# A change to a kernel

A Trainium2 kernel in raw Bass. Each change is traced through the code before it is run; then its result is given, and at the end why.

## The inputs

From the reference program:

~~~python
kernel_name = 'mk_flamingo_gated_d1_seqx_r2_9a6f6f'
~~~

The reference program's inputs, by name, type and shape:

~~~text
x: float32 [4, 1024, 1024]
ctx_1024: float32 [4, 1024, 512]
g_xattn: float32 [1]
g_ffn: float32 [1]
L0_xattn_in_proj_w: float32 [1024, 512]
L0_xattn_conv_w: float32 [1024, 1, 4]
L0_xattn_conv_b: float32 [1024]
L0_xattn_x_proj_w: float32 [64, 1024]
L0_xattn_dt_proj_w: float32 [1024, 32]
L0_xattn_dt_proj_b: float32 [1024]
L0_xattn_A_log: float32 [1024, 16]
L0_xattn_D: float32 [1024]
L0_ffn_router_w: float32 [1024, 16]
L0_ffn_router_b: float32 [16]
L0_ffn_expert_w: float32 [1024, 1024]
L0_ffn_expert_b: float32 [1024]
~~~

## The kernel

This version passes the check below. Parts that the changes do not touch are left out, as marked.

~~~python
from contextlib import ExitStack
import numpy as np
import concourse.bass as bass
from concourse import mybir
ALU = mybir.AluOpType
ACT = mybir.ActivationFunctionType
AX = mybir.AxisListType
F32 = mybir.dt.float32
U32 = mybir.dt.uint32
P = 128
B, L, D = 4, 1024, 1024
DM = 512
KC = DM // P
E = D // P
NS = 16
R = 32
TAPS = 4
HB = 2
T = L // HB
TT = T // P
NC = B * HB
NX = 16
TOPK = B * L // NX
EPS = 1e-5
GN = 2
GQ = NS // GN
G = E * GQ
NST = 4
BITS = 30
HALO = TAPS - 1
IN_SLOT = [s - G for s in (1, 4, 8, 11, 14, 18, 21, 25)]
XIN_SLOT = [s + 7 for s in IN_SLOT]
CONV_SLOT = [s + 8 for s in IN_SLOT]
SILU_SLOT, XP_SLOT, LOW_SLOT = [37 - G], [s - G for s in (38, 39, 40, 41)], [47 - G]
DTP_SLOT = [GQ * e - 16 for e in range(E)]
SP_SLOT = [GQ * e - 9 for e in range(E)]
REST_SLOT = [s + 1 for s in SP_SLOT]
DT_SLOT = [s + 2 for s in SP_SLOT]
DIAG_SLOT = [GQ * e + 4 for e in range(E)]
SKIP_SLOT = [GQ * e + 7 for e in range(E)]
SZ_SLOT = [9, 41]
Y_SLOT = [s + 4 for s in SKIP_SLOT]
YT_SLOT = [17, 22] + [s + 1 for s in Y_SLOT[2:]]
RES_SLOT = [s + 7 for s in YT_SLOT]
LN2_SLOT = [80 + 14 * t for t in range(TT)]
RS_SLOT = [s + 1 for s in LN2_SLOT]
XF_SLOT = [s + 6 for s in LN2_SLOT]
XFP_SLOT = [s + 7 * f + 1 for s in XF_SLOT for f in range(2)]
XFT_SLOT = [s + 6 for s in XFP_SLOT]
LG_SLOT = [s + 1 for s in XFT_SLOT]
SMI_SLOT, EXP_SLOT, SMO_SLOT = [LG_SLOT[-1] + 4], [LG_SLOT[-1] + 9], [LG_SLOT[-1] + 10]
def at(slots, g, began):
    return [(i, s // G) for i, s in enumerate(slots) if s % G == g and s // G <= began]
def n(b, o, K, k):
    return b * (HB * K) + (o * K + k)
def wait(eng, sem, value):
    if not (isinstance(value, int) and value <= 0):
        eng.wait_ge(sem, value)
def mamba_moe(nc, x, ctxT, g_xattn, g_ffn, winT, conv_w, conv_b, xpT, dtpT, dt_b, a_log, dvec,
              router_w, router_b, expert_w, expert_b, consts, row_masks, out):
    with ExitStack() as ctx:
        def sb(name, shape, dt=F32):
            return ctx.enter_context(nc.sbuf_tensor(name, shape, dt))
        def bank(name):
            return ctx.enter_context(nc.psum_tensor(name, [P, 512], F32))
        def sem(name):
            return ctx.enter_context(nc.semaphore(name))
        bc_dram = nc.dram_tensor("bc_scratch", [NC + 1, 2 * NS, T], F32, kind="Internal").ap()
        x2_dram = nc.dram_tensor("x2_scratch", [NC, P, TT, D], F32, kind="Internal").ap()
        xfT_dram = nc.dram_tensor("xfT_scratch", [NC, TT, P, E * P], F32, kind="Internal").ap()
# ... lines 71 to 88 left out
        mhalf = sb("mhalf", [P, B, E])
        ctx_sb = sb("ctx_sb", [P, KC, T])
        xt = sb("xt", [P, TT, D])
        sz = sb("sz", [P, E // 2, T])
        xin = [sb(f"xin{i}", [P, HALO + T]) for i in range(2)]
        halo = sb("halo", [P, E, HALO])
        u = [sb(f"u{i}", [P, E, T]) for i in range(2)]
        sp3 = sb("sp3", [P, 3, T])
        dt = [sb(f"dt{i}", [P, T]) for i in range(2)]
        dtu = [sb(f"dtu{i}", [P, T]) for i in range(2)]
        y = sb("y", [P, T])
        xpr = sb("xpr", [2 * R, T])
        bbc = sb("bbc", [P, NS, T])
        cbc = sb("cbc", [P, NS, T])
        decay = [sb(f"decay{i}", [P, GN, T]) for i in range(NST)]
        states = [sb(f"states{i}", [P, GN, T]) for i in range(NST)]
        carry = sb("carry", [P, E, NS])
        xr = [sb(f"xr{i}", [P, D]) for i in range(2)]
        xfT = sb("xfT", [P, E // 2, P])
        stats = [sb(f"stats{i}", [P, TT, 2, 6]) for i in range(2)]
        mv1 = sb("mv1", [P, B, E, 2])
        ve1 = sb("ve1", [P, B, E])
        ln1 = sb("ln1", [P, B, 2, E])
        cur = sb("cur", [P, 2, E])
        mv2 = sb("mv2", [P, TT, 2])
# ... lines 114 to 116 left out
        nb2 = sb("nb2", [P, TT])
        lg = sb("lg", [P, TT, NX])
        mx = sb("mx", [P, TT])
        sm = sb("sm", [P, TT])
        rc = sb("rc", [P, TT])
        S_tok = sb("S_tok", [P, TT, NC, NX])
        small = sb("small", [P, 16])
        bits = sb("bits", [P, 4], U32)
        coef = sb("coef", [P, TT, NC])
        pA = [bank("pA0"), bank("pA1")]
        pD = bank("pD")
        pY = [bank("pY0"), bank("pY1")]
        pT = bank("pT")
        pF = bank("pF")
        pL = bank("pL")
        s_w = sem("weights_in")
        s_c = sem("constants_ready")
        s_ctx = sem("context_in")
        s_dtp = [sem("dtp0_in"), sem("dtp1_in")]
        s_win = [sem("win0_in"), sem("win1_in")]
        s_x = sem("x_in")
        s_bcw = sem("bc_written")
        s_bcq = [sem(f"bc{q}_in") for q in range(GQ)]
        s_x2w = sem("x2_written")
        s_xfw = sem("xfT_written")
# ... lines 142 to 154 left out
        s_sp = sem("softplus_pieces")
# ... lines 156 to 178 left out
        s_pc = sem("dt_chain")
        s_dt = sem("dt_ready")
        s_hc = sem("states_times_c")
        s_x2 = sem("x2_ready")
        s_srt = sem("scores_turned")
        s_b = sem("search_step")
        s_cnt = sem("counts_summed")
        s_sel = sem("selection_step")
        s_sp2 = sem("selection_sums")
        s_mask = sem("masks_in")
        s_big = sem("expert_matrix_in")
        s_lx = [sem(f"xfT_in{t}") for t in range(TT)]
        s_l2 = [sem(f"x2_in{t}") for t in range(TT)]
        s_mm = sem("expert_product")
        s_o1 = sem("product_biased")
        s_o = sem("tile_done")
        s_out = [sem(f"out{t}_written") for t in range(TT)]
        block = ctx.enter_context(nc.Block())
        NW = 11
        EXP_LN = "natural_log_exp_and_others"
        def state_of(o, g):
            return states[g % NST]
        stage = [t[:].rearrange("p s t -> p (s t)") for t in decay]
        x_rows = x.rearrange("(b h) t d -> b (h t) d", h=HB)
        def eT(e):
            return slice(e * P, (e + 1) * P)
        ebias = cbc[:, 0:2, :].rearrange("p a t -> p (a t)")
        masks = cbc[:, 2, 0:2 * P + NC]
        same_expert = masks[:, 0:P]
        earlier = masks[:, P:2 * P]
        seg_of = masks[:, 2 * P:2 * P + NC]
        lt = [sz[:, 2 * i:2 * i + 2, :].rearrange("p a t -> p (a t)") for i in range(2)] + [xr[0][:], xr[1][:]]
        x2t = [xt[:, t, :] for t in range(TT)]
        ot = [u[1][:, 2 * t:2 * t + 2, :].rearrange("p a t -> p (a t)") for t in range(TT)]
        pC = [(pA[0], pA[1]), (pY[0], pY[1]), (pT, pF), (pD, pL)]
        wexp = bbc[:].rearrange("p (k a) t -> p k (a t)", k=E)
        srt = decay[0][:, 0, :]
        junk = decay[0][:, 1, :]
        gtm = decay[1][:, 0, :]
        eqm = decay[1][:, 1, :]
        cum = states[0][:, 0, :]
        sele = states[0][:, 1, :]
        ones = states[1][:, 0, :]
        @block.sync
        def _(sp):
            def w(dst, src):
                sp.dma_start(dst, src).then_inc(s_w, 16)
            def load_ctx(b, o):
                wait(sp, s_in, n(b, o, E, 0))
                sp.dma_start(ctx_sb[:], ctxT[b * HB + o]).then_inc(s_ctx, 16)
            def load_win(b, o, j):
                wait(sp, s_in, n(b, o, E, j - 1))
                sp.dma_start(win[j % 2][:], winT[j]).then_inc(s_win[j % 2], 16)
            def store_x2(b, o):
                wait(sp, s_x2, n(b, o, E, E))
                sp.dma_start(x2_dram[b * HB + o], xt[:]).then_inc(s_x2w, 16)
            def load_dtp(b, o, e):
                wait(sp, s_dtm, n(b, o, E, e - 1))
                sp.dma_start(dtp[e % 2][:], dtpT[e]).then_inc(s_dtp[e % 2], 16)
            def load_gate(b, o, part):
                wait(sp, s_y, n(b, o, E, part * (E // 2)))
                h = o % HB
                src = x_rows[b + o // HB].rearrange("(e p) d -> p e d", p=P)[
                    :, part * (E // 2):(part + 1) * (E // 2), h * T:(h + 1) * T]
                sp.dma_start(sz[:], src).then_inc(s_zx, 16)
            def load_stage(j):
                wait(sp, s_ln1, 2 * (j - 1) + 1)
                for t in range(TT):
                    k = j * TT + t
                    sp.dma_start(stage[t], x_rows[k // E, (k % E) * P:(k % E + 1) * P, :]).then_inc(s_stage[t], 16)
            def load_x(b, o):
                wait(sp, s_x2w, n(b, o, 16, 0))
                sp.dma_start(xt[:], x[b * HB + o].rearrange("(t p) d -> p t d", p=P)).then_inc(s_x, 16)
            def load_xr(b, o, t):
                wait(sp, s_xfp, n(b, o, 2 * TT, 2 * (t - 1)))
                sp.dma_start(xr[t % 2][:], x2_dram[b * HB + o, :, t, :]).then_inc(s_xr[t % 2], 16)
            def store_xfT(b, o, f):
                wait(sp, s_xfT, n(b, o, 2 * TT, f + 1))
                half_of = slice((f % 2) * 512, (f % 2 + 1) * 512)
                sp.dma_start(xfT_dram[b * HB + o, f // 2, :, half_of], xfT[:].rearrange("p k t -> p (k t)")).then_inc(s_xfw, 16)
            def store_bc(b, o):
                wait(sp, s_low, n(b, o, 1, 1))
                sp.dma_start(bc_dram[b * HB + o], xpr[R:2 * R, :]).then_inc(s_bcw, 16)
                wait(sp, s_bcw, n(b, o, 16, 16))
            def load_bc(b, o, q):
                wait(sp, s_hc, n(b, o - 1, G, (E - 1) * GQ + q + 1))
                for k, dst in ((0, bbc), (NS, cbc)):
                    src = bc_dram[b * HB + o, k + GN * q:k + GN * (q + 1), :].rearrange("s t -> (s t)")
                    src = src.rearrange("(a f) -> a f", a=1).broadcast_to([P, GN * T])
                    sp.dma_start(dst[:, GN * q:GN * (q + 1), :].rearrange("p s t -> p (s t)"), src) \
                        .then_inc(s_bcq[q], 16)
            WIN_SLOT = [IN_SLOT[j] - G + 1 for j in (E - 2, E - 1)] + [IN_SLOT[j] + 1 for j in range(E - 2)]
            GATE_SLOT = [s - 6 for s in SZ_SLOT]
            ST_SLOT = [9 + G]
            LX_SLOT = [9]
            XR_SLOT = [9 + G] * 2 + [XFP_SLOT[1] + 1, XFP_SLOT[3] + 1]
            XFW_SLOT = [s + 1 for s in XFT_SLOT]
            CTX_SLOT = [IN_SLOT[-1] - G + 1]
            BC_SLOT = [LOW_SLOT[0] + 1]
            DTW_SLOT = [DTP_SLOT[e] - 15 for e in range(E)]
            BCQ_SLOT = [q - GQ for q in range(GQ)]
# ... lines 280 to 300 left out
            def half(b, o, began):
                for g in range(G):
                    side(b, o, g, began)
# ... lines 304 to 323 left out
            load_dtp(0, 0, 2)
            load_dtp(0, 0, 3)
            for q in range(GQ):
                load_bc(0, 0, q)
            for h in range(HB):
                half(0, h, h)
            with sp.Fori(1, B) as b:
                for h in range(HB):
                    half(b, h, 2)
            for h in range(HB):
                for g in range(G):
                    for i, k in at(ST_SLOT, g, 2):
                        if k > h:
                            store_x2(B, h - k)
                            sp.wait_ge(s_x2w, n(B, 0, 16, 0))
                    for i, k in at(XR_SLOT, g, 2):
                        if k > h:
                            load_xr(B, h - k, i)
                    for i, k in at(XFW_SLOT, g, 2):
                        if k > h:
                            store_xfT(B, h - k, i)
            for q in range(GQ):
                sp.wait_ge(s_bcq[q], n(B, 0, 32, 32))
            sp.dma_start(wexp, expert_w.rearrange("(k p) f -> p k f", p=P)).then_inc(s_big, 16)
            sp.dma_start(ebias, expert_b.rearrange("(a f) -> a f", a=1).broadcast_to([P, D])).then_inc(s_big, 16)
            sp.dma_start(masks, row_masks).then_inc(s_mask, 16)
            sp.wait_ge(s_x2w, n(B, 0, 16, 0))
            sp.wait_ge(s_xfw, n(B, 0, 16 * 2 * TT, 0))
            sp.wait_ge(s_xfp, n(B, 0, 2 * TT, 0))
            sp.wait_ge(s_y, n(B, 0, E, 0))
            def load_tile(c, t, k):
                wait(sp, s_mm, k - (TT - 1))
                sp.dma_start(lt[t], xfT_dram[c, t]).then_inc(s_lx[t], 16)
                wait(sp, s_o, k - (TT - 1))
                sp.dma_start(x2t[t], x2_dram[c, :, t, :]).then_inc(s_l2[t], 16)
            def store_tile(c, t, k):
                sp.wait_ge(s_o, k + 1)
                sp.dma_start(out[c, t * P:(t + 1) * P, :], ot[t]).then_inc(s_out[t], 16)
            for t in range(TT):
                load_tile(0, t, t)
            with sp.Fori(1, NC) as c:
                for t in range(TT):
                    store_tile(c - 1, t, (c - 1) * TT + t)
# ... lines 367 to 369 left out
            for t in range(TT):
                sp.wait_ge(s_out[t], 16 * NC)
        @block.tensor
        def _(pe):
            def inproj(b, o, j, part):
                ks = range(part * (KC // 2), (part + 1) * (KC // 2))
                if part == 0:
                    inproj_waits(b, o, j)
                for k in ks:
                    mm = pe.matmul(pA[j % 2][:], win[j % 2][:, k, :], ctx_sb[:, k, :], start=(k == 0), stop=(k == KC - 1))
                if part == 1:
                    mm.then_inc(s_in, 1)
            def inproj_waits(b, o, j):
                wait(pe, s_ctx, n(b, o, 16, 16))
                wait(pe, s_win[j % 2], n(b, o, 16 * E // 2, 16 * (j // 2 + 1)))
                wait(pe, s_xin, n(b, o, E, j - 1))
                if j == 0:
                    wait(pe, s_low, n(b, o, 1, 0))
            def xproj(b, o, part):
                if part == 0:
                    wait(pe, s_u, n(b, o, 1, 1))
                    wait(pe, s_xin, n(b, o, E, E))
                for e in range(part * 2, part * 2 + 2):
                    mm = pe.matmul(pA[0][0:2 * R, :], xp[:, e, :], u[o % 2][:, e, :], start=(e == 0), stop=(e == E - 1))
                if part == 3:
                    mm.then_inc(s_xp, 1)
            def dtproj(b, o, e):
                wait(pe, s_low, n(b, o, 1, 1))
                wait(pe, s_dtp[e % 2], n(b, o, 16 * E // 2, 16 * (e // 2 + 1)))
                wait(pe, s_sp, n(b, o, E, e))
                pe.matmul(pD[:], dtp[e % 2][:], xpr[0:R, :], start=True, stop=True).then_inc(s_dtm, 1)
            def sum_states(b, o, g):
                e = g // GQ
                wait(pe, s_hc, n(b, o, G, g + 1))
                if g % GQ == 0:
                    wait(pe, s_y, n(b, o, E, e - 1))
                for i in range(GN):
                    mm = pe.matmul(pY[e % 2][:], ident, state_of(o, g)[:, i, :],
                                   start=(g % GQ == 0 and i == 0), stop=False)
                mm.then_inc(s_ns, 1)
            def add_skip(b, o, e):
                wait(pe, s_diag, n(b, o, E, e + 1))
                pe.matmul(pY[e % 2][:], ddiag[e % 2][:], u[o % 2][:, e, :], start=False, stop=True).then_inc(s_skip, 1)
            def turn_y(b, o, e):
                wait(pe, s_y, n(b, o, E, e + 1))
                wait(pe, s_x2, n(b, o, E, e))
                if e == 0:
                    wait(pe, s_x, n(b, o, 16, 16))
                pe.matmul(pT[:].rearrange("p (t d) -> p t d", t=TT), ident, xt[:, :, eT(e)], start=True, stop=False)
                for t in range(TT):
                    mm = pe.matmul(pT[:, eT(t)], y[:, eT(t)], tgid[:], start=False, stop=(t == TT - 1))
                mm.then_inc(s_yT, 1)
            def turn_xf(b, o, f):
                t = f // 2
                wait(pe, s_xf, n(b, o, TT, t + 1))
                wait(pe, s_xfT, n(b, o, 2 * TT, f))
                for k in range(4):
                    mm = pe.transpose(pF[:, eT(k)], xr[t % 2][:, eT(4 * (f % 2) + k)], ident)
                mm.then_inc(s_xfp, 1)
            def logits(b, o, f):
                t = f // 2
                wait(pe, s_xfT, n(b, o, 2 * TT, f + 1))
                if f == 0:
                    wait(pe, s_sm, n(b, o - 1, 6, 1))
                for k in range(4):
                    mm = pe.matmul(pL[:, t * NX:(t + 1) * NX], xfT[:, k, :], rw[:, 4 * (f % 2) + k, :],
                                   start=(f % 2 == 0 and k == 0), stop=(f % 2 == 1 and k == 3))
                mm.then_inc(s_lgm, 1)
            def side(b, o, g, began):
                for e, k in at(SKIP_SLOT, g, began):
                    add_skip(b, o - k, e)
                for j, k in at(IN_SLOT, g, began):
                    inproj(b, o - k, j, 0)
                for j, k in at([s + 1 for s in IN_SLOT], g, began):
                    inproj(b, o - k, j, 1)
                for i, k in at(XP_SLOT, g, began):
                    xproj(b, o - k, i)
                for e, k in at(DTP_SLOT, g, began):
                    dtproj(b, o - k, e)
                late(b, o, g, began)
            def late(b, o, g, began, least=0):
                for e, k in at(YT_SLOT, g, began):
                    if k >= least:
                        turn_y(b, o - k, e)
                for f, k in at(XFP_SLOT, g, began):
                    if k >= least:
                        turn_xf(b, o - k, f)
                for t, k in at(LG_SLOT, g, began):
                    if k >= least:
                        logits(b, o - k, t)
            def half(b, o, began):
                for g in range(G):
                    sum_states(b, o, g)
                    side(b, o, g, began)
# ... lines 464 to 472 left out
            for h in range(HB):
                half(0, h, h)
            with pe.Fori(1, B) as b:
                for h in range(HB):
                    half(b, h, 2)
            for h in range(HB):
                for g in range(G):
                    late(B, h, g, 2, h + 1)
            pe.wait_ge(s_sm, n(B, 0, 6, 0))
            pe.wait_ge(s_mask, 16)
            for j in range(TT):
                mm = pe.transpose(pF[:, eT(j)], S_tok[:, j, :, :].rearrange("p c s -> p (c s)"), ident)
            mm.then_inc(s_srt, 1)
            with pe.Fori(0, BITS) as i:
                pe.wait_ge(s_b, i * 4 + (2 + 2))
                pe.matmul(pD[:, 0:1], same_expert, small[:, 0:1], start=True, stop=True).then_inc(s_cnt, 1)
            pe.wait_ge(s_sel, 3)
            pe.matmul(pD[:, 2:3], same_expert, small[:, 1:2], start=True, stop=True)
            pe.matmul(pD[:, 4:5], earlier, cum[:, T - 1:T], start=True, stop=True).then_inc(s_sp2, 1)
            pe.wait_ge(s_sel, 8)
            for j in range(TT):
                mm = pe.matmul(pL[:, j * NC:(j + 1) * NC], sele[:, eT(j)], seg_of, start=True, stop=True)
            mm.then_inc(s_sp2, 1)
            pe.wait_ge(s_big, 32)
            def product(t, k, cc):
                pe.wait_ge(s_lx[t], (cc + 1) * 16)
                wait(pe, s_o1, k - (TT - 1))
                for hh in range(2):
                    for kk in range(E):
                        mm = pe.matmul(pC[t][hh][:], lt[t][:, eT(kk)], wexp[:, kk, hh * 512:(hh + 1) * 512],
                                       start=(kk == 0), stop=(kk == E - 1))
                mm.then_inc(s_mm, 1)
            pe.wait_ge(s_sel, 9)
            for t in range(TT):
                product(t, t, 0)
            with pe.Fori(1, NC) as c:
                for t in range(TT):
                    product(t, c * TT + t, c)
        @block.scalar
        def _(act):
            def xin_ready(b, o, j):
                wait(act, s_in, n(b, o, E, j + 1))
                wait(act, s_cv, n(b, o, HALO * E, HALO * (j - 1)))
                if j == 0:
                    wait(act, s_skip, n(b, o - 2, E, E))
                first = o % HB == 0
                nc.scalar.copy(xin[j % 2][:, 0:HALO], zero3[:] if first else halo[:, j, :])
                nc.scalar.copy(xin[j % 2][:, HALO:], pA[j % 2][:])
                if first:
                    nc.scalar.copy(halo[:, j, :], pA[j % 2][:, T - HALO:T])
                nc.scalar.activation(u[o % 2][:, j, :], pA[j % 2][:], ACT.Identity, bias=cb[:, j:j + 1],
                                     scale=cw[:, j, HALO:HALO + 1]).then_inc(s_xin, 1)
            def silu_u(b, o):
                wait(act, s_cv, n(b, o, HALO * E, HALO * E))
                uu = u[o % 2][:].rearrange("p e t -> p (e t)")
                nc.scalar.activation(uu, uu, ACT.Silu).then_inc(s_u, 1)
                nc.scalar.preload_act_table_set(EXP_LN)
            def low(b, o):
                wait(act, s_xp, n(b, o, 1, 1))
                wait(act, s_dtm, n(b, o, E, 0))
                wait(act, s_bcw, n(b, o, 16, 0))
                nc.scalar.copy(xpr[:], pA[0][0:2 * R, :]).then_inc(s_low, 1)
            def softplus(b, o, e):
                k = n(b, o, 2 * E, 2 * e)
                wait(act, s_dtm, n(b, o, E, e + 1))
                wait(act, s_dt, n(b, o, E, e))
                bias = dtb[:, e:e + 1]
                nc.scalar.activation(sp3[:, 0, :], pD[:], ACT.Abs, bias=bias).then_inc(s_spa, 1)
                act.wait_ge(s_spa, k + 1)
                nc.scalar.activation(sp3[:, 0, :], sp3[:, 0, :], ACT.Exp, scale=-1.0).then_inc(s_spa, 1)
                act.wait_ge(s_spa, k + 2)
                nc.scalar.activation(sp3[:, 1, :], sp3[:, 0, :], ACT.Identity, bias=1.0)
                nc.scalar.activation(sp3[:, 2, :], sp3[:, 0, :], ACT.Ln, bias=1.0)
                nc.scalar.activation(dt[e % 2][:], pD[:], ACT.Relu, bias=bias).then_inc(s_sp, 1)
            def decays(b, o, g):
                e, q = divmod(g, GQ)
                if q == 0:
                    wait(act, s_dt, n(b, o, E, e + 1))
                wait(act, s_scan, n(b, o, G, g - (NST - 1)))
                for i in range(GN):
                    s = e * NS + q * GN + i
                    a = nc.scalar.activation(decay[g % NST][:, i, :], dt[e % 2][:], ACT.Exp, scale=an[:, s:s + 1])
                a.then_inc(s_dec, 1)
            def diagonal(b, o, e):
                wait(act, s_skip, n(b, o, E, e - 1))
                nc.scalar.activation(ddiag[e % 2][:], ident, ACT.Copy, scale=dv[:, e:e + 1]).then_inc(s_diag, 1)
            def residual(b, o, e):
                wait(act, s_yT, n(b, o, E, e + 1))
                nc.scalar.copy(xt[:, :, eT(e)], pT[:].rearrange("p (t d) -> p t d", t=TT)).then_inc(s_x2, 1)
            def norm_x2(b, o, t):
                wait(act, s_rs2, n(b, o, TT, t + 1))
                nc.scalar.activation(xr[t % 2][:], xr[t % 2][:], ACT.Identity, bias=nb2[:, t:t + 1],
                                     scale=rs2[:, t:t + 1]).then_inc(s_xf, 1)
            def xfT_out(b, o, f):
                t = f // 2
                wait(act, s_xfp, n(b, o, 2 * TT, f + 1))
                wait(act, s_lgm, n(b, o, 2 * TT, f))
                wait(act, s_xfw, n(b, o, 16 * 2 * TT, 16 * f))
                nc.scalar.copy(xfT[:].rearrange("p k t -> p (k t)"), pF[:]) \
                    .then_inc(s_xfT, 1)
            def gate_silu(b, o, part):
                if part == 0:
                    wait(act, s_cur, n(b, o, 1, 1))
                wait(act, s_zx, n(b, o, 32, 16 * (part + 1)))
                for i in range(E // 2):
                    e = part * (E // 2) + i
                    nc.scalar.activation(sz[:, i, :], sz[:, i, :], ACT.Silu, bias=cur[:, 1, e:e + 1],
                                         scale=cur[:, 0, e:e + 1]).then_inc(s_sz, 1)
                nc.scalar.preload_act_table_set(EXP_LN)
            def router_exp(b, o):
                wait(act, s_sm, n(b, o, 6, 3))
                nc.scalar.activation(lg[:], lg[:], ACT.Exp).then_inc(s_ex, 1)
            def late(b, o, g, began, least=0):
                for e, k in at(RES_SLOT, g, began):
                    if k >= least:
                        residual(b, o - k, e)
                for f, k in at(XFT_SLOT, g, began):
                    if k >= least:
                        xfT_out(b, o - k, f)
                for t, k in at(XF_SLOT, g, began):
                    if k >= least:
                        norm_x2(b, o - k, t)
                for _, k in at(EXP_SLOT, g, began):
                    if k >= least:
                        router_exp(b, o - k)
            def half(b, o, began):
                for g in range(G):
                    decays(b, o, g)
                    for e, k in at(DIAG_SLOT, g, began):
                        diagonal(b, o - k, e)
                    for j, k in at(XIN_SLOT, g, began):
                        xin_ready(b, o - k, j)
                    for _, k in at(SILU_SLOT, g, began):
                        silu_u(b, o - k)
                    for _, k in at(LOW_SLOT, g, began):
                        low(b, o - k)
                    for e, k in at(SP_SLOT, g, began):
                        softplus(b, o - k, e)
                    for part, k in at(SZ_SLOT, g, began):
                        gate_silu(b, o - k, part)
                    late(b, o, g, began)
            act.wait_ge(s_w, 16 * NW)
            nc.scalar.activation(al[:], al[:], ACT.Exp).then_inc(s_c, 1)
            nc.scalar.activation(tg[:], gg[:], ACT.Tanh).then_inc(s_c, 1)
            nc.scalar.preload_act_table_set(EXP_LN)
            act.wait_ge(s_c, 6)
            for j in range(E):
                xin_ready(0, 0, j)
            silu_u(0, 0)
            low(0, 0)
            softplus(0, 0, 0)
            softplus(0, 0, 1)
            for h in range(HB):
                half(0, h, h)
            with act.Fori(1, B) as b:
                for h in range(HB):
                    half(b, h, 2)
            for h in range(HB):
                for g in range(G):
                    late(B, h, g, 2, h + 1)
        @block.vector
        def _(dve):
            def conv(b, o, j):
                wait(dve, s_xin, n(b, o, E, j + 1))
                for i in range(HALO):
                    k = n(b, o, HALO * E, HALO * j + i)
                    if i:
                        dve.wait_ge(s_cv, k)
                    nc.vector.scalar_tensor_tensor(out=u[o % 2][:, j, :], in0=xin[j % 2][:, i:i + T],
                                                   scalar=cw[:, j, i:i + 1], in1=u[o % 2][:, j, :],
                                                   op0=ALU.mult, op1=ALU.add).then_inc(s_cv, 1)
            def log1p_rest(b, o, e):
                wait(dve, s_sp, n(b, o, E, e + 1))
                nc.vector.scalar_tensor_tensor(out=sp3[:, 1, :], in0=sp3[:, 1, :], scalar=-1.0, in1=sp3[:, 0, :],
                                               op0=ALU.add, op1=ALU.subtract).then_inc(s_e1, 1)
            def input_of(b, o, g, i):
                e, q = divmod(g, GQ)
                if i == 0:
                    if q == 0:
                        wait(dve, s_dt, n(b, o, E, e + 1))
                    if e == 0:
                        wait(dve, s_bcq[q], n(b, o, 32, 32))
                    wait(dve, s_ns, n(b, o, G, g - (NST - 1)))
                nc.vector.tensor_tensor(state_of(o, g)[:, i, :], dtu[e % 2][:], bbc[:, GN * q + i, :], ALU.mult) \
                    .then_inc(s_dbu, 1)
            def keep_carry(b, o, g):
                e, q = divmod(g, GQ)
                dve.wait_ge(s_scan, n(b, o, G, g + 1))
                nc.vector.tensor_copy(carry[:, e, q * GN:(q + 1) * GN], state_of(o, g)[:, :, T - 1]).then_inc(s_carry, 1)
            def group(b, o, g):
                e, q = divmod(g, GQ)
# ... lines 664 to 671 left out
                for i in range(GN):
                    dve.wait_ge(s_dbu, n(b, o, GN * G, GN * g + i + 1))
                    if i == 0:
                        wait(dve, s_dec, n(b, o, G, g + 1))
# ... lines 676 to 680 left out
            def y_out(b, o, e):
                wait(dve, s_skip, n(b, o, E, e + 1))
                wait(dve, s_sz, n(b, o, E, e + 1))
                wait(dve, s_yT, n(b, o, E, e))
                nc.vector.tensor_tensor(y[:], pY[e % 2][:], sz[:, e % (E // 2), :], ALU.mult).then_inc(s_y, 1)
# ... lines 686 to 698 left out
            def row_ln1(b, o):
                wait(dve, s_sz, n(b, o, E, 0))
                nc.vector.tensor_scalar(cur[:], ln1[:, b, :, :], 1.0, None, ALU.mult).then_inc(s_cur, 1)
# ... lines 702 to 713 left out
            def softmax_in(b, o):
                wait(dve, s_lgm, n(b, o, 2 * TT, 2 * TT))
                nc.vector.tensor_tensor(lg[:], pL[:, 0:TT * NX].rearrange("p (t s) -> p t s", t=TT), rb[:], ALU.add) \
                    .then_inc(s_sm, 1)
                dve.wait_ge(s_sm, n(b, o, 6, 1))
                nc.vector.tensor_reduce(mx[:], lg[:], AX.X, ALU.max).then_inc(s_sm, 1)
                dve.wait_ge(s_sm, n(b, o, 6, 2))
                nc.vector.tensor_tensor(lg[:], lg[:], mx[:].rearrange("p (t a) -> p t a", a=1).broadcast_to([P, TT, NX]),
                                        ALU.subtract).then_inc(s_sm, 1)
            def softmax_out(b, o):
                wait(dve, s_ex, n(b, o, 1, 1))
                nc.vector.tensor_reduce(sm[:], lg[:], AX.X, ALU.add).then_inc(s_sm, 1)
                dve.wait_ge(s_sm, n(b, o, 6, 4))
                nc.vector.reciprocal(rc[:], sm[:]).then_inc(s_sm, 1)
                dve.wait_ge(s_sm, n(b, o, 6, 5))
                nc.vector.tensor_tensor(S_tok[:, :, b * HB + o, :], lg[:],
                                        rc[:].rearrange("p (t a) -> p t a", a=1).broadcast_to([P, TT, NX]),
                                        ALU.mult).then_inc(s_sm, 1)
            def late(b, o, g, began, least=0):
                for e, k in at(Y_SLOT, g, began):
                    if k >= least:
                        y_out(b, o - k, e)
                for t, k in at(LN2_SLOT, g, began):
                    if k >= least:
                        ln2_stats(b, o - k, t)
                for _, k in at(SMI_SLOT, g, began):
                    if k >= least:
                        softmax_in(b, o - k)
                for _, k in at(SMO_SLOT, g, began):
                    if k >= least:
                        softmax_out(b, o - k)
            def half(b, o, began):
                for g in range(G):
                    group(b, o, g)
                    for j, k in at(CONV_SLOT, g, began):
                        conv(b, o - k, j)
                    for e, k in at(REST_SLOT, g, began):
                        log1p_rest(b, o - k, e)
                    late(b, o, g, began)
                    if g == 4:
                        row_ln1(b, o)
# ... lines 755 to 766 left out
            dve.wait_ge(s_rs1, 1)
            nc.vector.scalar_tensor_tensor(out=ln1[:, :, 1, :], in0=mv1[:, :, :, 0], scalar=-1.0, in1=ln1[:, :, 0, :],
                                           op0=ALU.mult, op1=ALU.mult).then_inc(s_ln1b, 1)
            dve.wait_ge(s_ln1b, 2)
            for h in range(HB):
                half(0, h, h)
            with dve.Fori(1, B) as b:
                for h in range(HB):
                    half(b, h, 2)
            for h in range(HB):
                for g in range(G):
                    late(B, h, g, 2, h + 1)
            thr, bit, cand, step = (bits[:, i:i + 1] for i in range(4))
            dve.wait_ge(s_srt, 1)
            dve.wait_ge(s_ns, n(B, 0, G, 0))
            nc.vector.tensor_copy(srt, pF[:]).then_inc(s_b, 1)
            nc.vector.memset(thr, 0)
            nc.vector.memset(ones, 1.0)
            nc.vector.memset(bit, 1 << (BITS - 1)).then_inc(s_b, 1)
            with dve.Fori(0, BITS) as i:
                dve.wait_ge(s_b, i * 4 + 2)
                nc.vector.tensor_tensor(cand, thr, bit, ALU.bitwise_or).then_inc(s_b, 1)
                dve.wait_ge(s_b, i * 4 + 3)
                nc.vector.tensor_scalar(junk, srt, cand.bitcast(F32), 0.0, ALU.is_ge, ALU.add,
                                        accum_out=small[:, 0:1]).then_inc(s_b, 1)
# ... lines 792 to 796 left out
                nc.vector.tensor_tensor(thr, thr, step, ALU.bitwise_or).then_inc(s_b, 1)
            dve.wait_ge(s_b, BITS * 4 + 2)
            thf = thr.bitcast(F32)
            nc.vector.tensor_scalar(gtm, srt, thf, 0.0, ALU.is_gt, ALU.add, accum_out=small[:, 1:2])
# ... lines 801 to 805 left out
            dve.wait_ge(s_sel, 4)
            nc.vector.tensor_tensor(small[:, 4:5], small[:, 3:4], pD[:, 4:5], ALU.subtract).then_inc(s_sel, 1)
            dve.wait_ge(s_sel, 5)
            nc.vector.scalar_tensor_tensor(out=sele, in0=cum, scalar=small[:, 4:5], in1=eqm,
                                           op0=ALU.is_le, op1=ALU.mult).then_inc(s_sel, 1)
            dve.wait_ge(s_sel, 6)
            nc.vector.tensor_tensor(sele, sele, gtm, ALU.add).then_inc(s_sel, 1)
            dve.wait_ge(s_sel, 7)
            nc.vector.tensor_tensor(sele, sele, srt, ALU.mult).then_inc(s_sel, 1)
            dve.wait_ge(s_sp2, 2)
            nc.vector.tensor_scalar(coef[:], pL[:, 0:TT * NC].rearrange("p (t c) -> p t c", t=TT), tg[:, 1:2], None,
                                    ALU.mult).then_inc(s_sel, 1)
            dve.wait_ge(s_sel, 9)
            dve.wait_ge(s_big, 32)
            def finish(t, k, cc):
                dve.wait_ge(s_mm, k + 1)
                wait(dve, s_out[t], cc * 16)
                for hh in range(2):
                    z = nc.vector.tensor_tensor(ot[t][:, hh * 512:(hh + 1) * 512], pC[t][hh][:],
                                                ebias[:, hh * 512:(hh + 1) * 512], ALU.add)
                z.then_inc(s_o1, 1)
                dve.wait_ge(s_o1, k + 1)
                dve.wait_ge(s_l2[t], (cc + 1) * 16)
                nc.vector.scalar_tensor_tensor(out=ot[t], in0=ot[t], scalar=coef[:, t, cc:cc + 1] if isinstance(cc, int)
                                               else coef[:, t, bass.ds(cc, 1)], in1=x2t[t],
                                               op0=ALU.mult, op1=ALU.add).then_inc(s_o, 1)
            for t in range(TT):
                finish(t, t, 0)
            with dve.Fori(1, NC) as c:
                for t in range(TT):
                    finish(t, c * TT + t, c)
        @block.gpsimd
        def _(pool):
            def dt_block(b, o, e):
                k = n(b, o, 2 * E, 2 * e)
                wait(pool, s_e1, n(b, o, E, e + 1))
                nc.gpsimd.tensor_tensor(sp3[:, 2, :], sp3[:, 2, :], sp3[:, 1, :], ALU.subtract).then_inc(s_pc, 1)
                pool.wait_ge(s_pc, k + 1)
                nc.gpsimd.tensor_tensor(dt[e % 2][:], dt[e % 2][:], sp3[:, 2, :], ALU.add).then_inc(s_pc, 1)
                pool.wait_ge(s_pc, k + 2)
                wait(pool, s_dbu, n(b, o, GN * G, GN * GQ * (e - 1)))
                nc.gpsimd.tensor_tensor(dtu[e % 2][:], dt[e % 2][:], u[o % 2][:, e, :], ALU.mult).then_inc(s_dt, 1)
            def times_c(b, o, g):
                e, q = divmod(g, GQ)
                if e == 0:
                    wait(pool, s_bcq[q], n(b, o, 32, 32))
                if o % HB == 0:
                    wait(pool, s_carry, b * G + (g + 1))
                else:
                    wait(pool, s_scan, n(b, o, G, g + 1))
                st = state_of(o, g)
                nc.gpsimd.tensor_tensor(st[:], st[:], cbc[:, GN * q:GN * (q + 1), :], ALU.mult).then_inc(s_hc, 1)
            def rstd2(b, o, t):
                wait(pool, s_bn, n(b, o, 3 * TT, 3 * t + 3))
                nc.gpsimd.tensor_tensor(rs2[:, t:t + 1], ve2[:, t:t + 1], mhalf[:, 0, 0:1], ALU.pow).then_inc(s_pr, 1)
                pool.wait_ge(s_pr, n(b, o, TT, t + 1))
                nc.gpsimd.tensor_tensor(nb2[:, t:t + 1], nm2[:, t:t + 1], rs2[:, t:t + 1], ALU.mult).then_inc(s_rs2, 1)
            def late(b, o, g, began, least=0):
                for t, k in at(RS_SLOT, g, began):
                    if k >= least:
                        rstd2(b, o - k, t)
            def half(b, o, began):
                for g in range(G):
                    times_c(b, o, g)
                    for e, k in at(DT_SLOT, g, began):
                        dt_block(b, o - k, e)
                    late(b, o, g, began)
            pool.wait_ge(s_c, 5)
            pool.wait_ge(s_ln1b, 1)
            nc.gpsimd.tensor_tensor(ln1[:, :, 0, :], ve1[:], mhalf[:], ALU.pow).then_inc(s_rs1, 1)
            dt_block(0, 0, 0)
            for h in range(HB):
                half(0, h, h)
            with pool.Fori(1, B) as b:
                for h in range(HB):
                    half(b, h, 2)
            for h in range(HB):
                for g in range(G):
                    late(B, h, g, 2, h + 1)
def _row_masks():
    seg, ex = np.arange(P) // NX, np.arange(P) % NX
    same = ex[:, None] == ex[None, :]
    early = same & (seg[:, None] < seg[None, :])
    of = seg[:, None] == np.arange(NC)[None, :]
    return np.concatenate([same, early, of], axis=1).astype(np.float32)
def by_block(w):
    return np.moveaxis(w.reshape(E, P, *w.shape[1:]), 0, 1)
def kernel(**inputs):
    import concourse.bacc as _bacc
    from concourse.bass_utils import run_bass_kernel_spmd as _run
    a = {k: np.asarray(v) for k, v in inputs.items()}
    ctx = a["ctx_1024"].reshape(NC, T, KC, P).transpose(0, 3, 2, 1)
    arrays = {
        "x": a["x"].reshape(NC, T, D),
# ... lines 900 to 919 left out
    args = [nc.dram_tensor(f"in_{k}", v.shape, mybir.dt.from_np(v.dtype), kind="ExternalInput").ap()
            for k, v in arrays.items()]
    o = nc.dram_tensor("out", (NC, T, D), F32, kind="ExternalOutput").ap()
# ... lines 923 to 926 left out
~~~

## The check

Each version is built for the chip and then run in the instruction-level simulator with its race detector on. The run must end, and the outputs must be finite and agree with the reference within bounds. A version can fail by a data race, a semaphore race, a deadlock, NaN or inf, wrong values, a read of memory that it has not written, or a refusal by the build. The simulator fills memory that was never written with NaN and refuses most reads of bytes that still belong to an earlier tile.

## Change 1, to the kernel above

~~~diff
--- before.py
+++ after.py
@@ -7,6 +7,7 @@
 AX = mybir.AxisListType
 F32 = mybir.dt.float32
 U32 = mybir.dt.uint32
+F32R = mybir.dt.float32r
 P = 128
 B, L, D = 4, 1024, 1024
 DM = 512
@@ -28,6 +29,7 @@
 NST = 4
 BITS = 30
 HALO = TAPS - 1
+LOW_BITS = 12
 IN_SLOT = [s - G for s in (1, 4, 8, 11, 14, 18, 21, 25)]
 XIN_SLOT = [s + 7 for s in IN_SLOT]
 CONV_SLOT = [s + 8 for s in IN_SLOT]
@@ -98,10 +100,8 @@
         dtu = [sb(f"dtu{i}", [P, T]) for i in range(2)]
         y = sb("y", [P, T])
         xpr = sb("xpr", [2 * R, T])
-        bbc = sb("bbc", [P, NS, T])
-        cbc = sb("cbc", [P, NS, T])
-        decay = [sb(f"decay{i}", [P, GN, T]) for i in range(NST)]
-        states = [sb(f"states{i}", [P, GN, T]) for i in range(NST)]
+        decay = [sb(f"decay{i}", [P, GN, T]) for i in range(2)]
+        states = [sb(f"states{i}", [P, GN, T]) for i in range(2)]
         carry = sb("carry", [P, E, NS])
         xr = [sb(f"xr{i}", [P, D]) for i in range(2)]
         xfT = sb("xfT", [P, E // 2, P])
@@ -123,6 +123,17 @@
         small = sb("small", [P, 16])
         bits = sb("bits", [P, 4], U32)
         coef = sb("coef", [P, TT, NC])
+        with ExitStack() as scan:
+            def scan_sb(name, shape):
+                return scan.enter_context(nc.sbuf_tensor(name, shape, F32))
+            bbc = scan_sb("bbc", [P, NS, T])
+            cbc = scan_sb("cbc", [P, NS, T])
+            decay += [scan_sb(f"decay{i}", [P, GN, T]) for i in range(2, NST)]
+            states += [scan_sb(f"states{i}", [P, GN, T]) for i in range(2, NST)]
+        whi = sb("whi", [P, E, D], F32R)
+        wlo = sb("wlo", [P, E, D], F32R)
+        thi = [sb(f"thi{i}", [P, D], F32R) for i in range(2)]
+        tlo = [sb(f"tlo{i}", [P, D], F32R) for i in range(2)]
         pA = [bank("pA0"), bank("pA1")]
         pD = bank("pD")
         pY = [bank("pY0"), bank("pY1")]
@@ -186,7 +197,11 @@
         s_sel = sem("selection_step")
         s_sp2 = sem("selection_sums")
         s_mask = sem("masks_in")
-        s_big = sem("expert_matrix_in")
+        s_big = sem("expert_bias_in")
+        s_wr = [sem(f"expert_rows{i}_in") for i in range(4)]
+        s_cut = sem("cut")
+        s_hi = sem("high_half")
+        s_lo = sem("low_half")
         s_lx = [sem(f"xfT_in{t}") for t in range(TT)]
         s_l2 = [sem(f"x2_in{t}") for t in range(TT)]
         s_mm = sem("expert_product")
@@ -202,16 +217,17 @@
         x_rows = x.rearrange("(b h) t d -> b (h t) d", h=HB)
         def eT(e):
             return slice(e * P, (e + 1) * P)
-        ebias = cbc[:, 0:2, :].rearrange("p a t -> p (a t)")
-        masks = cbc[:, 2, 0:2 * P + NC]
+        wraw = [u[0][:, 2 * i:2 * i + 2, :].rearrange("p a t -> p (a t)") for i in range(4)]
+        ebias = sp3[:, 0:2, :].rearrange("p a t -> p (a t)")
+        masks = sp3[:, 2, 0:2 * P + NC]
         same_expert = masks[:, 0:P]
         earlier = masks[:, P:2 * P]
         seg_of = masks[:, 2 * P:2 * P + NC]
+        cut = [ctx_sb[:, 2 * i:2 * i + 2, :].rearrange("p a t -> p (a t)") for i in range(2)]
         lt = [sz[:, 2 * i:2 * i + 2, :].rearrange("p a t -> p (a t)") for i in range(2)] + [xr[0][:], xr[1][:]]
         x2t = [xt[:, t, :] for t in range(TT)]
         ot = [u[1][:, 2 * t:2 * t + 2, :].rearrange("p a t -> p (a t)") for t in range(TT)]
         pC = [(pA[0], pA[1]), (pY[0], pY[1]), (pT, pF), (pD, pL)]
-        wexp = bbc[:].rearrange("p (k a) t -> p k (a t)", k=E)
         srt = decay[0][:, 0, :]
         junk = decay[0][:, 1, :]
         gtm = decay[1][:, 0, :]
@@ -330,29 +346,37 @@
             with sp.Fori(1, B) as b:
                 for h in range(HB):
                     half(b, h, 2)
-            for h in range(HB):
-                for g in range(G):
-                    for i, k in at(ST_SLOT, g, 2):
-                        if k > h:
-                            store_x2(B, h - k)
-                            sp.wait_ge(s_x2w, n(B, 0, 16, 0))
-                    for i, k in at(XR_SLOT, g, 2):
-                        if k > h:
-                            load_xr(B, h - k, i)
-                    for i, k in at(XFW_SLOT, g, 2):
-                        if k > h:
-                            store_xfT(B, h - k, i)
+            def load_w(k):
+                wait(sp, s_lo, k - 3)
+                sp.dma_start(wraw[k % 4], expert_w[k * P:(k + 1) * P, :]).then_inc(s_wr[k % 4], 16)
+            tiles_left = [f for f in range(2 * TT) if XFW_SLOT[f] >= 2 * G]
+            for f in tiles_left[:-1]:
+                store_xfT(B, -2, f)
+            store_x2(B, -1)
+            sp.wait_ge(s_x2w, n(B, 0, 16, 0))
+            store_xfT(B, -2, tiles_left[-1])
+            load_xr(B, -1, 0)
+            load_xr(B, -1, 1)
+            sp.wait_ge(s_dt, n(B, 0, E, 1))
+            sp.wait_ge(s_sp, n(B, 0, E, 2))
             for q in range(GQ):
                 sp.wait_ge(s_bcq[q], n(B, 0, 32, 32))
-            sp.dma_start(wexp, expert_w.rearrange("(k p) f -> p k f", p=P)).then_inc(s_big, 16)
+            for k in range(4):
+                load_w(k)
+            for t in range(TT):
+                store_xfT(B, -1, 2 * t)
+                store_xfT(B, -1, 2 * t + 1)
+                if t < TT - 2:
+                    load_xr(B, -1, t + 2)
+                    load_w(2 * t + 4)
+                    load_w(2 * t + 5)
             sp.dma_start(ebias, expert_b.rearrange("(a f) -> a f", a=1).broadcast_to([P, D])).then_inc(s_big, 16)
             sp.dma_start(masks, row_masks).then_inc(s_mask, 16)
-            sp.wait_ge(s_x2w, n(B, 0, 16, 0))
             sp.wait_ge(s_xfw, n(B, 0, 16 * 2 * TT, 0))
             sp.wait_ge(s_xfp, n(B, 0, 2 * TT, 0))
             sp.wait_ge(s_y, n(B, 0, E, 0))
             def load_tile(c, t, k):
-                wait(sp, s_mm, k - (TT - 1))
+                wait(sp, s_lo, k + (E - (TT - 1)) if not isinstance(c, int) or c else 0)
                 sp.dma_start(lt[t], xfT_dram[c, t]).then_inc(s_lx[t], 16)
                 wait(sp, s_o, k - (TT - 1))
                 sp.dma_start(x2t[t], x2_dram[c, :, t, :]).then_inc(s_l2[t], 16)
@@ -483,9 +507,26 @@
             for j in range(TT):
                 mm = pe.transpose(pF[:, eT(j)], S_tok[:, j, :, :].rearrange("p c s -> p (c s)"), ident)
             mm.then_inc(s_srt, 1)
-            with pe.Fori(0, BITS) as i:
+            def product_rows(t, k, kk):
+                if kk == 0:
+                    pe.wait_ge(s_hi, k + (E + 1))
+                    pe.wait_ge(s_lo, k + (E + 1))
+                    wait(pe, s_o1, k - (TT - 1))
+                hi, lo = thi[t % 2], tlo[t % 2]
+                for x_part, w_part in ((hi, whi), (hi, wlo), (lo, whi)):
+                    for hh in range(2):
+                        mm = pe.matmul(pC[t][hh][:], x_part[:, eT(kk)],
+                                       w_part[:, kk, hh * 512:(hh + 1) * 512],
+                                       start=(kk == 0 and x_part is hi and w_part is whi),
+                                       stop=(kk == E - 1 and x_part is lo))
+                if kk == E - 1:
+                    mm.then_inc(s_mm, 1)
+            for i in range(BITS):
+                t, r = divmod(i, BITS // 3)
                 pe.wait_ge(s_b, i * 4 + (2 + 2))
                 pe.matmul(pD[:, 0:1], same_expert, small[:, 0:1], start=True, stop=True).then_inc(s_cnt, 1)
+                if r < E:
+                    product_rows(t, t, r)
             pe.wait_ge(s_sel, 3)
             pe.matmul(pD[:, 2:3], same_expert, small[:, 1:2], start=True, stop=True)
             pe.matmul(pD[:, 4:5], earlier, cum[:, T - 1:T], start=True, stop=True).then_inc(s_sp2, 1)
@@ -493,21 +534,13 @@
             for j in range(TT):
                 mm = pe.matmul(pL[:, j * NC:(j + 1) * NC], sele[:, eT(j)], seg_of, start=True, stop=True)
             mm.then_inc(s_sp2, 1)
-            pe.wait_ge(s_big, 32)
-            def product(t, k, cc):
-                pe.wait_ge(s_lx[t], (cc + 1) * 16)
-                wait(pe, s_o1, k - (TT - 1))
-                for hh in range(2):
-                    for kk in range(E):
-                        mm = pe.matmul(pC[t][hh][:], lt[t][:, eT(kk)], wexp[:, kk, hh * 512:(hh + 1) * 512],
-                                       start=(kk == 0), stop=(kk == E - 1))
-                mm.then_inc(s_mm, 1)
             pe.wait_ge(s_sel, 9)
-            for t in range(TT):
-                product(t, t, 0)
+            for kk in range(E):
+                product_rows(TT - 1, TT - 1, kk)
             with pe.Fori(1, NC) as c:
                 for t in range(TT):
-                    product(t, c * TT + t, c)
+                    for kk in range(E):
+                        product_rows(t, c * TT + t, kk)
         @block.scalar
         def _(act):
             def xin_ready(b, o, j):
@@ -627,9 +660,25 @@
             with act.Fori(1, B) as b:
                 for h in range(HB):
                     half(b, h, 2)
+            def high_w(k):
+                act.wait_ge(s_cut, k + 1)
+                nc.scalar.copy(whi[:, k, :], cut[k % 2]).then_inc(s_hi, 1)
+            def high_tile(t, k):
+                act.wait_ge(s_cut, k + (E + 1))
+                wait(act, s_mm, k - 1)
+                nc.scalar.copy(thi[t % 2][:], cut[t % 2]).then_inc(s_hi, 1)
             for h in range(HB):
                 for g in range(G):
                     late(B, h, g, 2, h + 1)
+                    for t, k in at(XF_SLOT, g, 2):
+                        if k == h + 1:
+                            high_w(2 * t)
+                            high_w(2 * t + 1)
+            for t in range(TT):
+                high_tile(t, t)
+            with act.Fori(1, NC) as c:
+                for t in range(TT):
+                    high_tile(t, c * TT + t)
         @block.vector
         def _(dve):
             def conv(b, o, j):
@@ -773,12 +822,33 @@
             with dve.Fori(1, B) as b:
                 for h in range(HB):
                     half(b, h, 2)
+            def high_bits(dst, src):
+                return nc.vector.tensor_scalar(dst.bitcast(U32), src.bitcast(U32), LOW_BITS, LOW_BITS,
+                                               ALU.logical_shift_right, ALU.logical_shift_left)
+            def cut_w(k):
+                dve.wait_ge(s_wr[k % 4], 16 * (k // 4 + 1))
+                if k == 0:
+                    dve.wait_ge(s_ctx, n(B, 1, 16, 16))
+                wait(dve, s_hi, k - 1)
+                wait(dve, s_lo, k - 1)
+                high_bits(cut[k % 2], wraw[k % 4]).then_inc(s_cut, 1)
+            def cut_tile(t, k, cc):
+                dve.wait_ge(s_lx[t], (cc + 1) * 16)
+                dve.wait_ge(s_hi, k + (E - 1))
+                dve.wait_ge(s_lo, k + (E - 1))
+                high_bits(cut[t % 2], lt[t]).then_inc(s_cut, 1)
             for h in range(HB):
                 for g in range(G):
                     late(B, h, g, 2, h + 1)
+                    for t, k in at(LN2_SLOT, g, 2):
+                        if k == h + 1:
+                            cut_w(2 * t)
+                            cut_w(2 * t + 1)
             thr, bit, cand, step = (bits[:, i:i + 1] for i in range(4))
             dve.wait_ge(s_srt, 1)
             dve.wait_ge(s_ns, n(B, 0, G, 0))
+            for t in range(TT - 1):
+                cut_tile(t, t, 0)
             nc.vector.tensor_copy(srt, pF[:]).then_inc(s_b, 1)
             nc.vector.memset(thr, 0)
             nc.vector.memset(ones, 1.0)
@@ -816,7 +886,7 @@
             nc.vector.tensor_scalar(coef[:], pL[:, 0:TT * NC].rearrange("p (t c) -> p t c", t=TT), tg[:, 1:2], None,
                                     ALU.mult).then_inc(s_sel, 1)
             dve.wait_ge(s_sel, 9)
-            dve.wait_ge(s_big, 32)
+            dve.wait_ge(s_big, 16)
             def finish(t, k, cc):
                 dve.wait_ge(s_mm, k + 1)
                 wait(dve, s_out[t], cc * 16)
@@ -829,11 +899,17 @@
                 nc.vector.scalar_tensor_tensor(out=ot[t], in0=ot[t], scalar=coef[:, t, cc:cc + 1] if isinstance(cc, int)
                                                else coef[:, t, bass.ds(cc, 1)], in1=x2t[t],
                                                op0=ALU.mult, op1=ALU.add).then_inc(s_o, 1)
-            for t in range(TT):
-                finish(t, t, 0)
+            cut_tile(TT - 1, TT - 1, 0)
+            finish(0, 0, 0)
             with dve.Fori(1, NC) as c:
                 for t in range(TT):
-                    finish(t, c * TT + t, c)
+                    cut_tile(t, c * TT + t, c)
+                    if t < TT - 1:
+                        finish(t + 1, (c - 1) * TT + (t + 1), c - 1)
+                    else:
+                        finish(0, c * TT, c)
+            for t in range(1, TT):
+                finish(t, (NC - 1) * TT + t, NC - 1)
         @block.gpsimd
         def _(pool):
             def dt_block(b, o, e):
@@ -879,9 +955,25 @@
             with pool.Fori(1, B) as b:
                 for h in range(HB):
                     half(b, h, 2)
+            def low_w(k):
+                pool.wait_ge(s_cut, k + 1)
+                nc.gpsimd.tensor_tensor(wlo[:, k, :], wraw[k % 4], cut[k % 2], ALU.subtract).then_inc(s_lo, 1)
+            def low_tile(t, k):
+                pool.wait_ge(s_cut, k + (E + 1))
+                wait(pool, s_mm, k - 1)
+                nc.gpsimd.tensor_tensor(tlo[t % 2][:], lt[t], cut[t % 2], ALU.subtract).then_inc(s_lo, 1)
             for h in range(HB):
                 for g in range(G):
                     late(B, h, g, 2, h + 1)
+                    for t, k in at(RS_SLOT, g, 2):
+                        if k == h + 1:
+                            low_w(2 * t)
+                            low_w(2 * t + 1)
+            for t in range(TT):
+                low_tile(t, t)
+            with pool.Fori(1, NC) as c:
+                for t in range(TT):
+                    low_tile(t, c * TT + t)
 def _row_masks():
     seg, ex = np.arange(P) // NX, np.arange(P) % NX
     same = ex[:, None] == ex[None, :]
~~~

### Trace

1. The hunks, in order.
 - Names: `F32R` and `LOW_BITS = 12` are added.
 - Allocation: `bbc`, `cbc`, `decay2/3` and `states2/3` move into an inner `ExitStack`. `whi`, `wlo`, `thi` and `tlo` follow it.
 - Semaphores: `s_wr[4]`, `s_cut`, `s_hi` and `s_lo` are new. `s_big` now counts only the bias.
 - Views: `wraw` on u[0], `ebias`/`masks` on sp3, `cut` on ctx_sb. `wexp` is gone.
 - SP: the drain is rewritten, `load_w` is added, and `load_tile` waits on `s_lo`.
 - PE: the search is unrolled, with `product_rows` interleaved.
 - ACT, DVE, Pool: `high_*`, `cut_*`, `low_*`. The DVE finish loop is skewed.

2. Space and overlay. Freed per partition: bbc 32 KiB, cbc 32, decay2/3 8, states2/3 8, so 80 KiB. New: whi 32, wlo 32, thi 8, tlo 8, so 80 KiB. With stack-like reuse the total does not grow, and whi lies on bbc, wlo on cbc, thi on decay2/3, tlo on states2/3. The search views use only decay[0..1] and states[0..1], which are outside the inner stack.

3. Are the old owners finished? The last bbc/cbc writers are the prefetch loads for the half past the end. SP runs `sp.wait_ge(s_bcq[q], n(B, 0, 32, 32))` before `load_w`, `cut_w` waits `s_wr`, and ACT and Pool wait `s_cut`. bbc is read by DVE, and DVE waited on `s_dbu` itself; cbc is read by Pool, and SP waited `s_hc` for those reads in `load_bc`, ahead of the prefetch loads. `thi` is written after `s_cut >= E+1`, thus after every scan read of decay. `tlo` needs the PE reads of states2/3 finished: DVE runs `dve.wait_ge(s_ns, n(B, 0, G, 0))` before `cut_tile`. Ordered.

4. Is u[0] free for `wraw`? Negative slots make half (3,1) run work for half 8, which writes u[0]: xin, conv, SiLU, xproj, and dt_block 0 (DT_SLOT[0] = -7). Softplus runs for e = 0 and 1 (slots -9, -1), while REST_SLOT[1] = 0 does not run for half 8. So `s_dt` ends at n(B,0,E,1) and `s_sp` at n(B,0,E,2), exactly the two SP waits. dt_block 0 follows dtproj, low and xproj, so every u[0] user is done. The same waits free sp3: its last reader is that dt_block and its last writer that softplus.

5. Is ctx_sb free for `cut`? CTX_SLOT = 25-64-64+1 = -102, which is two halves ahead at g=26. Half 7 then loads index 9, and `n(B, 1, 16, 16)` = 160 is ten loads. That load waits s_in = 72, which all nine inprojs give. `side` and the prologue of SP are partly left out, so the count rests on the slot table. It closes on those numbers.

6. Does the SP drain deadlock? XFW_SLOT = 94,101,108,115,122,129,136,143, so `tiles_left` = 5,6,7. SP stores f5 and f6, then `store_x2(B, -1)`, which needs residual 7 (slot 75, g=11). On ACT the blocks before g=11 are xfT_out 5 (g=0) and 6 (g=7), and 6 needs only f5 stored. f7 (g=14) needs f6. Then xr 0 and 1 wait s_xfp 54 and 56, which PE reaches by slot 136, g=8, with no need of a new xr. No cycle there.

7. Weight pipeline. LN2 = 80,94,108,122 and RS = 81,95,109,123 all have k=1, so they run in h=0. XF = 86,100,114,128, and the last has k=2 at g=0, run in h=1 by `k == h + 1`. So there are eight each of cut, high and low. Trips:
 - cut 0,1 wait for no halves.
 - cut 2 waits hi>=1 and lo>=1, from ACT g=22 and Pool g=17.
 - load_w(4) waits lo>=1 and is issued after stores f0,f1, whose ACT copies (g=29,36) need norm 0 and no later weight.
 - cut 4 (g=44) takes it.
 - load_w(6) and (7) wait lo>=3 and 4, after f3 (g=50). cut 6 at g=58 follows.
 `wraw` reuse at k waits lo>=k-3, which covers low and cut of k-4. `cut` reuse waits entry k-2 in both halves. Closed.

8. Tile pipeline. Tile k is entry E+k. `cut_tile` waits k+E-1, so entry k-2 is done in both halves. `thi`/`tlo` reuse waits s_mm>=k-1, product k-2. The reload of lt waits lo >= k+5, so low of tile k-4 is done, and that followed its cut. For c=0 the conditional gives 0, with sz and xr freed by the s_y and s_xfp waits. Before the search, cut 2 needs hi and lo >= 9, and those need no product. High 2 needs product 0, which PE issues in trips 0 to 7. Tile 1 comes in trips 10 to 17, tile 2 in 20 to 27. Only t=0..2 arise, since 29//10 = 2.

9. PSUM. Tile 0 uses pA: its ACT readers precede high 0 on ACT, and PE waits `s_hi`. Tile 1 uses pY: PE itself waited s_y in turn_y. Tile 2 uses pT and pF: residual reads came before on ACT, and the `srt` copy is covered by s_b>=4. Tile 3 uses pD and pL, after `pe.wait_ge(s_sel, 9)`, which follows the last pD and pL reads. Does the search's `start=True` on pD hurt open product groups? The Trainium skill's PSUM page confines that clear to one 2 KiB bank, and tiles 0 to 2 lie in others. Each product bank starts once, at kk=0 hi×whi, and ends at lo×whi.

10. Skewed finish. DVE: cut 3, finish 0, then cut 4, finish 1, cut 5, finish 2, cut 6, finish 3, cut 7, finish 4. SP stores 0 after s_o 1 and can load tile 4 (lo>=9). It stores 3 after finish 3, before cut 7 needs that load. PE product 4 waits o1>=1, from finish 0. In the last trip, t=3 does cut 31 and finish 28; 29 to 31 come after. Bias: one DMA gives 16, and `dve.wait_ge(s_big, 16)` matches. Three SP lines at the loop's end are left out.

11. Operands. Masking is a shift pair on uint32 views, and the Trainium skill's page on DVE scalar operands makes logical shifts exact on raw bits. Clearing 12 bits leaves 12 significant ones in the high part, and three cross products drop only lo×lo. The matmul operands are both float32r, written by ACT copy and Pool subtract directly into float32r tensors. Pool reads only SBUF. Each wlo and whi row is written before s_hi/s_lo reach E+1. The skill does not give float32r's precision or its producer rules; this is the remaining uncertainty.

12. Weighing. No fault was followed to a failure. The riskiest access is the weight DMA into u[0] with the overlay on bbc/cbc, closed by `sp.wait_ge(s_dt, n(B, 0, E, 1))` and the `s_bcq` waits. Residual doubt: float32r handling by the builder and the left-out lines. The forecast is a pass.

Verdict before the run: it passes the check (chance of passing: 77 in 100).

### Result

The version passed the check.

## Why change 1 passed

A near version deadlocked:

~~~text
DeadlockException: Deadlock detected!
simulate(): machine quiescent with 46 timeline(s) still parked — deadlock:
  core 0 I-10198: parked on SemWait { wait: SyncWait { sync_type: semaphore, id: 119, ant_name: Some("x2_back0"), wait_mode: sem_ge_imm, wait_value: Some(240), wait_reg: None }, receive_overhead_ns: 7 }
  core 0 I-11739: parked on SemWait { wait: SyncWait { sync_type: semaphore, id: 156, ant_name: Some("ln2_steps"), wait_mode: sem_ge_imm, wait_value: Some(87), wait_reg: None }, receive_overhead_ns: 35 }
[cut]
~~~

From that version to this one:

~~~diff
--- before.py
+++ after.py
@@ -350,6 +350,10 @@
                 wait(sp, s_lo, k - 3)
                 sp.dma_start(wraw[k % 4], expert_w[k * P:(k + 1) * P, :]).then_inc(s_wr[k % 4], 16)
+            tiles_left = [f for f in range(2 * TT) if XFW_SLOT[f] >= 2 * G]
+            for f in tiles_left[:-1]:
+                store_xfT(B, -2, f)
             store_x2(B, -1)
             sp.wait_ge(s_x2w, n(B, 0, 16, 0))
+            store_xfT(B, -2, tiles_left[-1])
             load_xr(B, -1, 0)
             load_xr(B, -1, 1)
@@ -668,5 +672,5 @@
                     late(B, h, g, 2, h + 1)
                     for t, k in at(XF_SLOT, g, 2):
-                        if k > h:
+                        if k == h + 1:
                             high_w(2 * t)
                             high_w(2 * t + 1)
@@ -838,5 +842,5 @@
                     late(B, h, g, 2, h + 1)
                     for t, k in at(LN2_SLOT, g, 2):
-                        if k > h:
+                        if k == h + 1:
                             cut_w(2 * t)
                             cut_w(2 * t + 1)
@@ -963,5 +967,5 @@
                     late(B, h, g, 2, h + 1)
                     for t, k in at(RS_SLOT, g, 2):
-                        if k > h:
+                        if k == h + 1:
                             low_w(2 * t)
                             low_w(2 * t + 1)
~~~

The riskiest place is the rewritten drain, where SP, ACT and DVE each need the others.
`XFW_SLOT` gives 129, 136 and 143 for f = 5, 6, 7, so half 6 still owes three stores. On ACT, `xfT_out` 6 (g=7) waits for store 5 and stands before residual 7 (g=11). `store_x2(B, -1)` needs residual 7. The loop `for f in tiles_left[:-1]:` puts stores 5 and 6 ahead of it.

The second place is `if k == h + 1:` for `XF_SLOT`. Its last value, 128, gives k=2 at g=0. With `k > h` that block would also run in h=0, where `high_w(6)` waits `s_cut` 7, while the first `cut_w` stands at g=16.

The near version had both faults; by the code, either alone stops ACT before residual 7. SP then hangs in `store_x2` and never issues `load_xr(B, -1, 0)`. That fits the message: `x2_back0` 240 is the fifteenth load, half 7, t=0, and `ln2_steps` 87 is 7·12+3, the wait of `rstd2` for that tile. The declarations of those two semaphores are left out and the message is cut, so this pairing is likely, not printed. The rule comes from the code's in-order queues and waits.

On a chip. No chip run of this version is shown, and a pass in the simulator leaves that open.

The trace in hindsight. The forecast was right. Step 6 decided it, placing stores 5 and 6 before `store_x2`; step 7 recorded the guard that runs the last XF block only in h=1. One false phrase is in step 6: "the ACT blocks before g=11 are xfT_out 5 (g=0) and 6 (g=7)". `norm_x2` 3 of half 6 (slot 128, g=0) and residual 6 (slot 67, g=3) also stand there; neither needs a tail store, so the conclusion holds. Step 4 has two more: `xproj` and `dt_block` 0 read u[0] and do not write it, and the last reader of sp3 is softplus 1 itself (its Exp, Identity and Ln), which runs after dt_block 0; the `s_dt` and `s_sp` waits cover both, so that conclusion holds too. The other counts recompute, among them 54, 56, 72 and 160. Steps 4, 5 and 10 rested in part on left-out SP, DVE or prologue lines. The result settles in the simulator the doubt of step 11: the build accepted the float32r operands and the values were within bounds.

To carry over. When the drain of a software-pipelined loop is rewritten by hand, list every store that earlier halves still owe and place each before any wait whose producer stands behind it. Evaluate a guard such as `k > h` for a slot that reaches k=2, since it can fire in two halves.
